# A change to a kernel

A Trainium2 kernel in raw Bass. Each change is traced through the code before it is run; then its result is given, and at the end why.

## The inputs

From the reference program:

~~~python
kernel_name = 'mk_hybrid_d1_jaxref_r4_68a8c7'
~~~

The reference program's inputs, by name, type and shape:

~~~text
L0_attn_a_x: float32 [8, 512, 256]
L0_attn_a_Wq: float32 [256, 256]
L0_attn_a_Wk: float32 [256, 256]
L0_attn_a_Wv: float32 [256, 256]
L0_attn_a_Wo: float32 [256, 256]
L0_attn_b_w_qkv: float32 [3072, 256]
L0_attn_b_w_out: float32 [256, 1024]
L0_attn_b_rel_bias: float32 [511, 16]
L0_ffn_Wg: float32 [256, 1]
L0_ffn_Wq: float32 [256, 256]
L0_ffn_Wk: float32 [256, 256]
L0_ffn_Wv: float32 [256, 256]
L0_ffn_Wo: float32 [256, 256]
~~~

## The kernel

This version passes the check below. Parts that the changes do not touch are left out, as marked.

~~~python
from contextlib import ExitStack
import concourse.bass as bass
from concourse import mybir
F32 = mybir.dt.float32
F32R = mybir.dt.float32r
BF16 = mybir.dt.bfloat16
ALU = mybir.AluOpType
ACT = mybir.ActivationFunctionType
P = 128
B, T, D = 8, 512, 256
NT, NC = T // P, D // P
H = 16
DH = D // H
DB = 64
CAP = T // 2
NS = CAP // P
GAP = 32
NG = H // 4
REL = 2 * 256 - 1
BAND = T + (NT - 1) * P
BANDS = 3
EPS = 1e-5
FAR = 1e30
SB = 4
CAUSAL, BIASED, FFN = "causal", "biased", "ffn"
LAYERS = (CAUSAL, FFN, BIASED, FFN)
class Ring:
    def __init__(self):
        self.n = 0
    def take(self):
        self.n += 1
        return self.n - 1
HELD = {CAUSAL: 4, BIASED: 3, FFN: 8}
AHEAD = {CAUSAL: 3, BIASED: 3, FFN: 6}
MASK_AHEAD = {CAUSAL: 2, FFN: 3}
NORM_LAG = {CAUSAL: 1, BIASED: 1, FFN: 3}
PT_HELD = {CAUSAL: 5, BIASED: 3, FFN: 6}
Q_HELD = {CAUSAL: 4, BIASED: 4, FFN: 8}
GROUP = {CAUSAL: 4, BIASED: 2, FFN: 4}
TURN_FIRST = (BIASED,)
NEXT_TURNS = (3, 5, 7, 9)
def layer_steps(l):
    for what, n in attention_steps(LAYERS[l]):
        yield what, n
        if l == len(LAYERS) - 1 and what == "scores" and n in NEXT_TURNS:
            yield "next_turn", NEXT_TURNS.index(n)
def attention_steps(layer):
    out = []
    ahead, lag, group = AHEAD[layer], NORM_LAG[layer], GROUP[layer]
    for n in range(H + ahead + 1):
        if layer is BIASED:
            if n == 0:
                out.append(("pair", 0))
            if n % 2 == 0 and n + 2 < H:
                out.append(("pair", n // 2 + 1))
        else:
            more = MASK_AHEAD[layer]
            for m in range(more + 1) if n == 0 else range(n + more, n + more + 1):
                if m < H:
                    out.append(("mask", m))
        h = n - ahead
        if 0 <= h < H and layer in TURN_FIRST:
            out.append(("turn", h))
        if n < H:
            out.append(("scores", n))
        if 0 <= n - lag < H:
            out.append(("norm", n - lag))
        if 0 <= h < H and layer not in TURN_FIRST:
            out.append(("turn", h))
        if h >= 1 and h % group == 0:
            out.append(("values", h // group - 1))
    return out
def hybrid_kernel(nc, x_in, wqk_a, wv_a, wo_a, w_b, wo_b, band_in, wg_f, wq_f, wk_f, wv_f, wo_f,
                  cos_in, sin_in, head_mask_in, out):
    with ExitStack() as ctx:
        def sb(name, shape, dt=F32):
            return ctx.enter_context(nc.sbuf_tensor(name, shape, dt))
        def sem(name):
            return ctx.enter_context(nc.semaphore(name))
# ... lines 80 to 94 left out
        before = sb("before", [P, P], BF16)
        ones = sb("ones", [P, P], BF16)
# ... lines 97 to 107 left out
        work = sb("work", [P, 8 * T])
# ... lines 109 to 118 left out
        PT = sb("PT", [P, 5 * 10 * P])
# ... lines 120 to 123 left out
        gate = sb("gate", [P, NT])
        gate_row = sb("gate_row", [P, T])
        rank = sb("rank", [P, NT])
        tie = sb("tie", [P, NT, P], BF16)
        logit_products = probs[:, 0:2 * T].rearrange("p (t d) -> p t d", d=D)
        xn_next = PT[:, 6 * T:8 * T].rearrange("p (t d) -> p t d", d=D)
        qk_next = PT[:, 8 * T:12 * T].rearrange("p (t n) -> p t n", t=NT)
        partner = probs[:, 8 * T:12 * T].rearrange("p (t n) -> p t n", t=NT)
        OTa = work[:, 0:NG * T].rearrange("p (g n) -> p g n", g=NG)
        OTb = work[:, :].rearrange("p (m n) -> p m n", m=8)
        OTf = work[:, 0:NG * CAP].rearrange("p (g n) -> p g n", g=NG)
        spread = work[:, 2 * T:4 * T].rearrange("p (s n) -> p s n", s=NS)
        pick = work[:, 4 * T:6 * T].rearrange("p (t n) -> p t n", t=NT)
        above = work[:, 6 * T:8 * T].bitcast(BF16).rearrange("p (t n) -> p t n", t=NT)
        of = work[:, 6 * T:7 * T].rearrange("p (s n) -> p s n", s=NS)
        xgT = work[:, 7 * T:8 * T].rearrange("p (c n) -> p c n", c=NC)
        Qm = Vb[:, :, :, :].rearrange("p r t n -> p r (t n)")
        KT = xn[:, :, :].rearrange("p (c t) d -> p c (t d)", c=2)
        Qmf = Vb[:, :, :, :].rearrange("p r (e u) n -> p (r e) (u n)", e=2)
        KTf = KT[:, 0, :].rearrange("p (c n) -> p c n", c=2)
        ps_s = ctx.enter_context(nc.psum_tensor("ps_s", [P, SB, T], F32))
        ps_t = ctx.enter_context(nc.psum_tensor("ps_t", [P, SB, T], F32))
        w_early = sem("w_early")
        w_late = sem("w_late")
        consts = sem("consts")
# ... lines 149 to 151 left out
        s_full = sem("s_full")
        s_used = sem("s_used")
        t_full = sem("t_full")
        t_used = sem("t_used")
# ... lines 156 to 166 left out
        exp_done = sem("exp_done")
        rtotal_done = sem("rtotal_done")
        norm_done = sem("norm_done")
        logit_done = sem("logit_done")
        sig_exp_done = sem("sig_exp_done")
        sig_sum_done = sem("sig_sum_done")
        gate_done = sem("gate_done")
        row_done = sem("row_done")
        above_done = sem("above_done")
        rank_done = sem("rank_done")
        pick_done = sem("pick_done")
        q_high_done = sem("q_high_done")
        k_high_done = sem("k_high_done")
        k_parts_done = sem("k_parts_done")
        band_loaded = [sem(f"band_loaded{i}") for i in range(BANDS)]
        batch_sems = range(s_full.num, band_loaded[-1].num + 1)
        NL = len(LAYERS)
        NHEADS = NL * H
        heads_before = [l * H for l in range(NL)]
        W_EARLY, W_LATE, CONSTS = 11 * 16, 2 * 16, 10
        def turned_by_vector(layer, k):
            return layer is FFN or layer is CAUSAL and k < 2
        s_ring, t_ring = Ring(), Ring()
        slots = {}
        for l, layer in enumerate(LAYERS):
            if layer is BIASED:
                slots[l, "xT"] = [t_ring.take() for _ in range(NC)]
            if l == NL - 1:
                slots["next", "xT"] = [t_ring.take() for _ in range(NC)]
                slots["next", "qk"] = [t_ring.take() for _ in range(NT)]
                slots["next", "v"] = [t_ring.take()]
# ... lines 198 to 205 left out
                slots[l, "v"] = s_ring.take()
            for what, n in layer_steps(l):
                if what == "next_turn":
                    slots["next", "qkT", n] = t_ring.take()
                if what == "pair":
                    slots[l, "pair", n] = s_ring.take(), t_ring.take(), t_ring.take()
                if what == "scores":
                    slots[l, "scores", n] = [s_ring.take() for _ in range(1 if layer is FFN else NT)]
                if what == "turn":
                    slots[l, "turn", n] = [("s", s_ring.take()) if turned_by_vector(layer, k) else ("t", t_ring.take())
                                           for k in range(1 if layer is FFN else NT)]
                if what == "values":
                    slots[l, "values", n] = s_ring.take()
            if layer is FFN:
                slots[l, "o"] = t_ring.take()
            slots[l, "y"] = [s_ring.take() for _ in range(NT // 2)]
        NSS, NTS = s_ring.n, t_ring.n
        assert NSS % SB == 0 and NTS % SB == 0, (NSS, NTS)
        ahead_ring = Ring()
# ... lines 225 to 229 left out
        norm_no = {"first": 0, 1: 0, 2: 1, "next": 2, 3: 3}
        def s_bank(n):
            return ps_s[:, n % SB, :]
        def t_bank(n):
            return ps_t[:, n % SB, :]
        def widths(layer):
            return {CAUSAL: [P * (q + 1) for q in range(NT)], BIASED: [T] * NT, FFN: [CAP] * NS}[layer]
        units_before = []
        n_units = 0
        for layer in LAYERS:
            units_before.append(n_units)
            n_units += H * len(widths(layer))
        def unit(l, h, q):
            w = widths(LAYERS[l])
            o = (h % HELD[LAYERS[l]]) * sum(w) + sum(w[:q])
            return probs[:, o:o + w[q]]
        def pt(l, h, k):
            layer = LAYERS[l]
            if layer is FFN:
                o = (h % PT_HELD[layer]) * NS * CAP + k * CAP
                return PT[:, o:o + CAP]
            if layer is BIASED:
                o = (h % PT_HELD[layer]) * NT * T + k * T
                return PT[:, o:o + T]
            starts = [0, 4 * P, 7 * P, 9 * P, 10 * P]
            o = (h % PT_HELD[layer]) * starts[-1] + starts[k]
            return PT[:, o:o + starts[k + 1] - starts[k]]
        mask_before = {l: sum(H for k in range(l) if LAYERS[k] is not BIASED) for l in range(NL)}
        NMASK = sum(H for k in LAYERS if k is not BIASED)
        ffn_no = {l: sum(1 for k in range(l) if LAYERS[k] is FFN) for l in range(NL)}
        NF = 2
        xv = x_in.rearrange("b (t p) d -> b p t d", p=P)
        ov = out.rearrange("b (t p) d -> b p t d", p=P)
        def s_slot(n):
            if n >= SB:
                nc.tensor.wait_ge(s_used, n - SB + 1)
            return s_bank(n)
        def t_slot(n):
            if n >= SB:
                nc.tensor.wait_ge(t_used, n - SB + 1)
            return t_bank(n)
        def product(o, pairs):
            for i, (w, r) in enumerate(pairs):
                last = nc.tensor.matmul(o, w, r, start=(i == 0), stop=(i == len(pairs) - 1))
            return last
        def moments(dve, which, src, i):
# ... lines 276 to 286 left out
            v.tensor_scalar(veps[:, 2 * i:2 * i + 2], mv[:, 2 * i:2 * i + 2, 1], EPS, None,
                            ALU.add).then_inc(veps_done, 1)
        def normalise(dve, which, src, dst, i):
            v = nc.vector
            tiles = range(2 * i, 2 * i + 2)
            k = 2 * norm_no[which] + i + 1
            dve.wait_ge(rstd_done, k)
            for t in tiles:
                last = v.tensor_scalar(dst[:, t, :], src[:, t, :], mv[:, t, 0:1], rstd[:, t:t + 1],
                                       ALU.subtract, ALU.mult)
            last.then_inc(xn_done, 1)
        def inverse_deviations(pool, which):
            for i in range(2):
                pool.wait_ge(veps_done, 2 * norm_no[which] + i + 1)
                nc.gpsimd.tensor_tensor(rstd[:, 2 * i:2 * i + 2], veps[:, 2 * i:2 * i + 2], pow_half[:, 0:2],
                                        ALU.pow).then_inc(rstd_done, 1)
        def transpose_input(pe, which, key, src):
            for i in range(2):
                pe.wait_ge(xn_done, 2 * norm_no[which] + i + 1)
                for c in range(NC):
                    n = slots[key, "xT"][c]
                    o = t_slot(n) if i == 0 else t_bank(n)
                    for t in range(2 * i, 2 * i + 2):
                        last = nc.tensor.transpose(o[:, t * P:(t + 1) * P], src[:, t, c * P:(c + 1) * P], ident[:])
                    if i == 1:
                        last.then_inc(t_full, 1)
        def move_input(act, key):
            for c in range(NC):
                act.wait_ge(t_full, slots[key, "xT"][c] + 1)
                nc.scalar.activation(xnT[:, c, :], t_bank(slots[key, "xT"][c]), ACT.Copy).then_inc(t_used, 1)
        def project_qk(pe, which, tiles):
            pe.wait_ge(t_used, slots[which, "xT"][-1] + 1)
            for t in tiles:
                product(t_slot(slots[which, "qk"][t]), [(xnT[:, c, t * P:(t + 1) * P], wqk[:, c, :])
                                                        for c in range(NC)]).then_inc(t_full, 1)
        def move_qk(act, which, tiles):
            for t in tiles:
                n = slots[which, "qk"][t]
                act.wait_ge(t_full, n + 1)
                nc.scalar.activation(qk_next[:, t, :], t_bank(n), ACT.Copy).then_inc(t_used, 1)
# ... lines 327 to 345 left out
        def add_partners(pool):
            for t in range(NT):
                pool.wait_ge(partner_done, t + 1)
                nc.gpsimd.tensor_tensor(qk_next[:, t, :], qk_next[:, t, :], partner[:, t, :],
                                        ALU.add).then_inc(rope_done, 1)
        def project_v(pe, which, i):
            o = t_slot(slots[which, "v"][i])
            for j in range(2):
                t = 2 * i + j
                last = product(o[:, j * D:(j + 1) * D], [(xnT[:, c, t * P:(t + 1) * P], wva[:, c, :]) for c in range(NC)])
            last.then_inc(t_full, 1)
        def move_v(act, which, i):
            n = slots[which, "v"][i]
            act.wait_ge(t_full, n + 1)
            nc.scalar.activation(Vpad[:, 2 * i:2 * i + 2, :, 0:DH],
                                 t_bank(n).rearrange("p (t h d) -> p t h d", t=2, h=H), ACT.Copy).then_inc(t_used, 1)
        def turn_qk(pe, which, c):
            o = t_slot(slots[which, "qkT", c])
            pe.wait_ge(rope_done, NT)
            for t in range(NT):
                last = nc.tensor.transpose(o[:, t * P:(t + 1) * P], qk_next[:, t, c * P:(c + 1) * P], ident[:])
            last.then_inc(t_full, 1)
        def move_turned(act, which, c):
            n = slots[which, "qkT", c]
            act.wait_ge(t_full, n + 1)
            nc.scalar.activation(QTa[:, c, :] if c < 2 else KTa[:, c - 2, :], t_bank(n), ACT.Copy).then_inc(t_used, 1)
        with nc.Block() as first:
            @first.sync
            def _(sp):
                sp.dma_start(xin[:], xv[0]).then_inc(x_loaded, 16)
                for dst, src in ((wqk, wqk_a), (cos_t, cos_in), (sin_t, sin_in), (wva, wv_a), (head_mask, head_mask_in),
                                 (woa, wo_a), (wg, wg_f), (wqf, wq_f), (wkf, wk_f), (wvf, wv_f), (wof, wo_f)):
                    sp.dma_start(dst[:], src).then_inc(w_early, 16)
                sp.dma_start(wb[:], w_b).then_inc(w_late, 16)
                sp.dma_start(wob[:], wo_b).then_inc(w_late, 16)
                sp.sem_inc(x_stored, 16)
                sp.wait_ge(w_early, W_EARLY)
            @first.gpsimd
            def _(pool):
                g = nc.gpsimd
                steps = [0]
                def then(ins):
                    steps[0] += 1
                    ins.then_inc(const_step, 1)
                    pool.wait_ge(const_step, steps[0])
# ... lines 391 to 405 left out
                for s in range(NS):
                    g.iota(slot_col[:, s:s + 1], pattern=[[1, 1]], base=P * s, channel_multiplier=1,
                           allow_small_or_imprecise_dtypes=True).then_inc(consts, 1)
                pool.wait_ge(consts, CONSTS)
        with nc.Block() as start:
            @start.vector
            def _(dve):
                dve.wait_ge(x_loaded, 16)
                for i in range(2):
                    moments(dve, "first", xin, i)
                for i in range(2):
                    normalise(dve, "first", xin, xn_next, i)
                rotate(dve, "first")
            @start.gpsimd
            def _(pool):
                inverse_deviations(pool, "first")
                add_partners(pool)
            @start.tensor
            def _(pe):
                transpose_input(pe, "first", "first", xn_next)
                project_qk(pe, "first", range(NT))
                for i in range(2):
                    project_v(pe, "first", i)
                for c in range(4):
                    turn_qk(pe, "first", c)
            @start.scalar
            def _(act):
                move_input(act, "first")
                move_qk(act, "first", range(NT))
                for i in range(2):
                    move_v(act, "first", i)
                for c in range(4):
                    move_turned(act, "first", c)
        nc.all_engine_barrier(sems_to_clear=batch_sems)
        with nc.Fori(0, B) as it:
            with nc.Block(no_gpsimd_drain=True) as block:
                @block.sync
                def _(sp):
                    def load_band(n):
                        sp.dma_start(band[:, n % BANDS, :], band_in[n]).then_inc(band_loaded[n % BANDS], 16)
                    for n in range(BANDS):
                        load_band(n)
                    sp.wait_ge(s_used, slots[0, "y"][-1] + 1)
                    sp.dma_start(xin[:], xv[(it + 1) % B]).then_inc(x_loaded, 16)
                    for n in range(BANDS, H):
                        sp.wait_ge(s_used, slots[LAYERS.index(BIASED), "scores", n - BANDS][-1] + 1)
                        load_band(n)
                    sp.wait_ge(x_done, 1)
                    sp.dma_start(ov[it], x[:]).then_inc(x_stored, 16)
                @block.gpsimd
                def _(pool):
                    g = nc.gpsimd
                    for l, layer in enumerate(LAYERS):
                        if l == NL - 1:
                            inverse_deviations(pool, "next")
                        if l > 0:
                            inverse_deviations(pool, l)
                        if l == NL - 1:
                            add_partners(pool)
                        for what, n in layer_steps(l):
                            if what == "mask":
                                if n == 0 and layer is FFN:
                                    pool.wait_ge(t_used, slots[l, "q"][1] + 1)
                                if n >= Q_HELD[layer]:
                                    pool.wait_ge(s_full, slots[l, "scores", n - Q_HELD[layer]][-1] + 1)
                                src = QTa[:, n // 8, :] if layer is CAUSAL else QTf[:, n // 8, :]
                                dst = Qm[:, n % 4, :] if layer is CAUSAL else Qmf[:, n % 8, :]
                                g.tensor_scalar(dst, src, head_mask[:, n % 8:n % 8 + 1], 1.0, ALU.mult,
                                                ALU.mult).then_inc(mask_done, 1)
                            if what == "pair":
                                pool.wait_ge(t_used, slots[l, "pair", n][1] + 1)
                                for e in range(2):
                                    g.tensor_scalar(Kparts[:, n % 2, e, 0, :], KT[:, e, :], 1.0, 1.0, ALU.mult,
                                                    ALU.mult).then_inc(k_high_done, 1)
                                for e in range(2):
                                    pool.wait_ge(k_high_done, 2 * n + e + 1)
                                    g.tensor_tensor(Kparts[:, n % 2, e, 1, :], KT[:, e, :],
                                                    Kparts[:, n % 2, e, 0, :].bitcast(F32),
                                                    ALU.subtract).then_inc(k_parts_done, 1)
                            if what == "norm":
                                h = n
                                pool.wait_ge(rtotal_done, heads_before[l] + h + 1)
                                for q in range(len(widths(layer))):
                                    last = g.tensor_scalar(unit(l, h, q), unit(l, h, q), rtotal[:, h % 8, q:q + 1], 1.0,
# ... lines 490 to 492 left out
                def _(act):
                    a = nc.scalar
                    def full(n):
                        act.wait_ge(t_full, n + 1)
                    def exps(l, h):
                        layer = LAYERS[l]
                        for q in range(len(widths(layer))):
                            slot = slots[l, "scores", h][0 if layer is FFN else q]
                            if layer is BIASED:
                                if q == 0:
                                    act.wait_ge(peak_done, h + 1)
                            elif layer is CAUSAL or q == 0:
                                act.wait_ge(s_used, slot + 1)
                            a.activation(unit(l, h, q), unit(l, h, q), ACT.Exp, bias=peak[:, h % 8, q:q + 1],
                                         scale=1.0 if layer is BIASED else -1.0,
                                         accum_out=total[:, h % 8, q:q + 1]).then_inc(exp_done, 1)
                    for l, layer in enumerate(LAYERS):
# ... lines 510 to 513 left out
                        if layer is FFN:
                            act.wait_ge(logit_done, ffn_no[l] + 1)
                            a.activation(gate[:], z[:], ACT.Exp, scale=-1.0).then_inc(sig_exp_done, 1)
                            if l == NL - 1:
                                move_qk(act, "next", range(NT))
                                move_v(act, "next", 0)
                            n = slots[l, "gather"]
                            full(n)
                            a.activation(xgT, t_bank(n).rearrange("p (c n) -> p c n", c=NC), ACT.Copy).then_inc(t_used, 1)
                            if l == NL - 1:
                                move_v(act, "next", 1)
                            for m in range(2):
                                n = slots[l, "q"][m]
                                full(n)
                                a.activation(QTf[:, m, :], t_bank(n)[:, 0:CAP], ACT.Copy,
                                             scale=-float(DH) ** -0.5).then_inc(t_used, 1)
                            n = slots[l, "k"]
                            full(n)
                            a.activation(KTf, t_bank(n).rearrange("p (c n) -> p c n", c=2), ACT.Copy).then_inc(t_used, 1)
                        for what, n in layer_steps(l):
                            if what == "pair":
# ... lines 535 to 538 left out
                                for e in range(2):
                                    for half in range(2):
                                        last = a.activation(KT[half * DB:(half + 1) * DB, e, :],
                                                            t_bank(ks)[e * DB:(e + 1) * DB, :], ACT.Copy)
                                last.then_inc(t_used, 1)
                                full(vs)
                                if n >= 4:
                                    act.wait_ge(s_full, slots[l, "values", n - 4] + 1)
                                a.activation(Vb[:, n % 4], t_bank(vs).rearrange("p (t n) -> p t n", t=NT),
                                             ACT.Copy).then_inc(t_used, 1)
                            if what == "next_turn":
                                move_turned(act, "next", n)
                            if what == "scores":
                                exps(l, n)
                            if what == "turn" and any(ring == "t" for ring, _ in slots[l, "turn", n]):
                                old = n - PT_HELD[layer]
                                if old >= 0:
                                    act.wait_ge(s_full, slots[l, "values", old // GROUP[layer]] + 1)
                                for k, (ring, m) in enumerate(slots[l, "turn", n]):
                                    if ring == "t":
                                        full(m)
                                        lo = k * P if layer is CAUSAL else 0
                                        a.activation(pt(l, n, k), t_bank(m)[:, lo:T], ACT.Copy).then_inc(t_used, 1)
                        if layer is FFN:
                            n = slots[l, "o"]
                            full(n)
                            a.activation(of, t_bank(n).rearrange("p (s n) -> p s n", s=NS), ACT.Copy).then_inc(t_used, 1)
                @block.vector
                def _(dve):
                    v = nc.vector
                    def full(n):
                        dve.wait_ge(s_full, n + 1)
                    def layer_norm(l, i):
                        normalise(dve, l, x, xn, i)
                        if LAYERS[l] is FFN:
                            dve.wait_ge(xn_done, 2 * norm_no[l] + i + 1)
                            for t in range(2 * i, 2 * i + 2):
                                last = v.tensor_tensor_reduce(out=logit_products[:, t, :], in0=xn[:, t, :], in1=wg[:],
                                                              scale=1.0, scalar=0.0, op0=ALU.mult, op1=ALU.add,
                                                              accum_out=z[:, t:t + 1])
                            if i == 1:
                                last.then_inc(logit_done, 1)
                    for l, layer in enumerate(LAYERS):
                        if layer is FFN:
                            f = ffn_no[l]
                            dve.wait_ge(sig_exp_done, f + 1)
                            v.tensor_scalar_add(z[:], gate[:], 1.0).then_inc(sig_sum_done, 1)
                            dve.wait_ge(sig_sum_done, f + 1)
                            v.reciprocal(gate[:], z[:]).then_inc(gate_done, 1)
                            n = slots[l, "row"]
                            full(n)
                            v.tensor_copy(gate_row[:], s_bank(n)).then_inc(s_used, 1)
                            dve.wait_ge(s_used, n + 1)
                            for t in range(NT):
                                own = slice(t * P, (t + 1) * P)
                                v.scalar_tensor_tensor(out=tie[:, t, :], in0=gate_row[:, own], scalar=gate[:, t:t + 1],
                                                       in1=before[:], op0=ALU.is_equal, op1=ALU.mult)
                            for t in range(NT):
                                last = v.tensor_scalar(above[:, t, 0:(t + 1) * P], gate_row[:, 0:(t + 1) * P],
                                                       gate[:, t:t + 1], None, ALU.is_lt)
                                if t < NT - 1:
                                    v.tensor_scalar(above[:, t, (t + 1) * P:T], gate_row[:, (t + 1) * P:T],
                                                    gate[:, t:t + 1], None, ALU.is_le)
                            last.then_inc(above_done, 1)
                            cn, rn = slots[l, "rank"]
                            full(cn)
                            v.tensor_copy(rank[:], s_bank(cn)[:, 0:NT]).then_inc(s_used, 1)
                            dve.wait_ge(s_used, cn + 1)
                            for t in range(NT):
                                last = v.tensor_scalar(pick[:, t, :], slot_row[:], rank[:, t:t + 1], None, ALU.is_equal)
                            last.then_inc(pick_done, 1)
                            full(rn)
                            for s in range(NS):
                                last = v.scalar_tensor_tensor(out=spread[:, s, :], in0=s_bank(rn),
                                                              scalar=slot_col[:, s:s + 1], in1=gate_row[:],
                                                              op0=ALU.is_equal, op1=ALU.mult)
                            last.then_inc(s_used, 1)
                            if l == NL - 1:
                                rotate(dve, "next")
                            n = slots[l, "v"]
                            full(n)
                            v.tensor_copy(Vf[:, :, :, 0:DH],
                                          s_bank(n).rearrange("p (t h d) -> p t h d", t=NS, h=H)).then_inc(s_used, 1)
                        def inverse(h):
                            dve.wait_ge(exp_done, units_before[l] + (h + 1) * len(widths(layer)))
                            w = len(widths(layer))
                            v.reciprocal(rtotal[:, h % 8, 0:w], total[:, h % 8, 0:w]).then_inc(rtotal_done, 1)
                        for what, n in layer_steps(l):
                            if what == "pair":
                                m = slots[l, "pair", n][0]
                                full(m)
                                for e in range(2):
                                    rows = slice(e * DB, (e + 1) * DB)
                                    v.tensor_scalar(Qparts[rows, (2 * n + e) % 4, :], s_bank(m)[rows, :], float(DB) ** -0.5,
                                                    None, ALU.mult).then_inc(q_high_done, 1)
                                for e in range(2):
                                    rows, others = slice(e * DB, (e + 1) * DB), slice((1 - e) * DB, (2 - e) * DB)
                                    dve.wait_ge(q_high_done, 2 * n + e + 1)
                                    last = v.scalar_tensor_tensor(out=Qparts[others, (2 * n + e) % 4, :],
                                                                  in0=s_bank(m)[rows, :], scalar=float(DB) ** -0.5,
                                                                  in1=Qparts[rows, (2 * n + e) % 4, :].bitcast(F32),
                                                                  op0=ALU.mult, op1=ALU.subtract)
                                last.then_inc(s_used, 1)
                            if what == "scores":
                                if n >= HELD[layer]:
                                    ring, m = slots[l, "turn", n - HELD[layer]][-1]
                                    dve.wait_ge(s_full if ring == "s" else t_full, m + 1)
                                if layer is BIASED:
                                    dve.wait_ge(band_loaded[n % BANDS], 16 * (n // BANDS + 1))
                                for q, w in enumerate(widths(layer)):
                                    m = slots[l, "scores", n][0 if layer is FFN else q]
                                    if layer is not FFN or q == 0:
                                        dve.wait_ge(s_full, m + 1)
                                    if layer is FFN:
                                        src, add = s_bank(m)[:, q * CAP:(q + 1) * CAP], hide[:, 0:CAP]
# ... lines 654 to 663 left out
                                    if layer is not FFN or q == NS - 1:
                                        last.then_inc(s_used, 1)
                                if layer is BIASED:
                                    dve.wait_ge(s_used, slots[l, "scores", n][-1] + 1)
                                    v.tensor_scalar(peak[:, n % 8, :], peak[:, n % 8, :], -1.0, None,
                                                    ALU.mult).then_inc(peak_done, 1)
                            if what == "norm":
                                inverse(n)
                            if what == "turn" and any(ring == "s" for ring, _ in slots[l, "turn", n]):
                                old = n - PT_HELD[layer]
                                if old >= 0:
                                    dve.wait_ge(s_full, slots[l, "values", old // GROUP[layer]] + 1)
                                for k, (ring, m) in enumerate(slots[l, "turn", n]):
                                    if ring == "s":
                                        full(m)
                                        if layer is FFN:
                                            o = (n % PT_HELD[layer]) * NS * CAP
                                            dst = PT[:, o:o + NS * CAP]
                                        else:
                                            dst = pt(l, n, k)
                                        lo = k * P if layer is CAUSAL else 0
                                        v.tensor_copy(dst, s_bank(m)[:, lo:T]).then_inc(s_used, 1)
                            if what == "values":
                                m = slots[l, "values", n]
                                full(m)
                                dst = {CAUSAL: OTa, BIASED: OTb, FFN: OTf}[layer][:, n, :]
                                v.tensor_copy(dst, s_bank(m)[:, 0:CAP if layer is FFN else T]).then_inc(s_used, 1)
                        if l == NL - 2:
                            dve.wait_ge(x_loaded, it * 16 + 32)
                            for i in range(2):
                                moments(dve, "next", xin, i)
                            for i in range(2):
                                normalise(dve, "next", xin, xn_next, i)
                        for i in range(NT // 2):
# ... lines 698 to 701 left out
                            last = v.tensor_tensor(x[:, 2 * i:2 * i + 2, :], (xin if l == 0 else x)[:, 2 * i:2 * i + 2, :],
                                                   s_bank(n).rearrange("p (t d) -> p t d", t=2), ALU.add)
                            last.then_inc(s_used, 1)
                            if l < NL - 1:
                                dve.wait_ge(s_used, n + 1)
                                moments(dve, l + 1, x, i)
                        if l < NL - 1:
                            for i in range(2):
                                layer_norm(l + 1, i)
                    dve.wait_ge(s_used, slots[NL - 1, "y"][-1] + 1)
                    dve.sem_inc(x_done, 1)
                @block.tensor
                def _(pe):
                    te = nc.tensor
                    def s_ready(n):
                        pe.wait_ge(s_used, n + 1)
                    def t_ready(n):
                        pe.wait_ge(t_used, n + 1)
                    for l, layer in enumerate(LAYERS):
                        if layer is BIASED:
# ... lines 722 to 726 left out
                        if layer is FFN:
                            f = ffn_no[l]
                            pe.wait_ge(gate_done, f + 1)
                            o = s_slot(slots[l, "row"])
                            for t in range(NT):
                                last = te.transpose(o[:, t * P:(t + 1) * P], gate[:, t:t + 1].to_broadcast([P, P]), ident[:])
                            last.then_inc(s_full, 1)
                            if l == NL - 1:
                                project_qk(pe, "next", range(2, NT))
                            pe.wait_ge(above_done, f + 1)
                            cn, rn = slots[l, "rank"]
                            o = s_slot(cn)
                            for i in range(NT):
                                own = slice(i * P, (i + 1) * P)
                                last = product(o[:, i:i + 1], [(tie[:, i, :], ones[:, 0:1])] +
                                               [(above[:, t, own], ones[:, 0:1]) for t in range(NT)])
                            last.then_inc(s_full, 1)
                            o = s_slot(rn)
                            for t in range(NT):
                                last = te.matmul(o, ones[:], above[:, t, :], start=(t == 0), stop=(t == NT - 1))
                                if t == 0:
                                    for i in range(NT):
                                        te.matmul(o[:, i * P:(i + 1) * P], ones[:], tie[:, i, :], start=False, stop=False)
                            last.then_inc(s_full, 1)
                            if l == NL - 1:
                                project_v(pe, "next", 0)
                            pe.wait_ge(pick_done, f + 1)
                            o = t_slot(slots[l, "gather"])
                            for c in range(NC):
                                last = product(o[:, c * CAP:(c + 1) * CAP], [(xn[:, t, c * P:(c + 1) * P], pick[:, t, :])
                                                                             for t in range(NT)])
                            last.then_inc(t_full, 1)
                            if l == NL - 1:
                                project_v(pe, "next", 1)
                            t_ready(slots[l, "gather"])
                            for m in range(2):
                                product(t_slot(slots[l, "q"][m])[:, 0:CAP],
                                        [(wqf[:, c, m * P:(m + 1) * P], xgT[:, c, :]) for c in range(NC)]).then_inc(t_full, 1)
                            o = t_slot(slots[l, "k"])
                            for m in range(2):
                                last = product(o[:, m * CAP:(m + 1) * CAP],
                                               [(wkf[:, c, m * P:(m + 1) * P], xgT[:, c, :]) for c in range(NC)])
                            last.then_inc(t_full, 1)
                            o = s_slot(slots[l, "v"])
                            for s in range(NS):
                                last = product(o[:, s * D:(s + 1) * D],
                                               [(xgT[:, c, s * P:(s + 1) * P], wvf[:, c, :]) for c in range(NC)])
                            last.then_inc(s_full, 1)
                            t_ready(slots[l, "k"])
                            s_ready(slots[l, "v"])
                        for what, n in layer_steps(l):
                            if what == "pair":
                                if n == 0:
                                    pe.wait_ge(w_late, W_LATE)
                                qs, ks, vs = slots[l, "pair", n]
                                product(t_slot(ks), [(wb[:, c, 1, n * P:(n + 1) * P], xnT[:, c, :])
                                                     for c in range(NC)]).then_inc(t_full, 1)
                                product(s_slot(qs), [(wb[:, c, 0, n * P:(n + 1) * P], xnT[:, c, :])
                                                     for c in range(NC)]).then_inc(s_full, 1)
                                o = t_slot(vs)
                                for t in range(NT):
# ... lines 788 to 793 left out
                            if what == "scores":
                                if layer is BIASED:
                                    s_ready(slots[l, "pair", n // 2][0])
                                    pe.wait_ge(k_parts_done, n + 1)
                                else:
                                    pe.wait_ge(mask_done, mask_before[l] + n + 1)
                                    keys = KTa[:, n // 8, :] if layer is CAUSAL else KTf[:, n // 8, :]
                                for q, w in enumerate(widths(layer)):
# ... lines 802 to 813 left out
                                    if layer is not FFN or q == NS - 1:
                                        last.then_inc(s_full, 1)
                            if what == "turn":
                                pe.wait_ge(norm_done, heads_before[l] + n + 1)
                                for k, (ring, m) in enumerate(slots[l, "turn", n]):
                                    o = s_slot(m) if ring == "s" else t_slot(m)
# ... lines 820 to 823 left out
                                    for q, i in blocks:
                                        at = (i * CAP if layer is FFN else 0) + q * P
                                        last = te.transpose(o[:, at:at + P], unit(l, n, q)[:, i * P:(i + 1) * P],
                                                            ident[:])
                                    last.then_inc(s_full if ring == "s" else t_full, 1)
                            if what == "values":
                                size = GROUP[layer]
                                heads = range(size * n, size * n + size)
                                for ring in "st":
                                    m = [m for r, m in slots[l, "turn", heads[-1]] if r == ring]
                                    if m:
                                        (s_ready if ring == "s" else t_ready)(m[-1])
                                m = slots[l, "values", n]
                                o = s_slot(m)
                                if layer is BIASED:
                                    t_ready(slots[l, "pair", n][2])
                                rows = P // size
                                for k in range(NS if layer is FFN else NT):
                                    for e, h in enumerate(heads):
                                        lo = k * P if layer is CAUSAL else 0
                                        hi = CAP if layer is FFN else T
                                        w = Vb[:, n % 4, k, e * DB:(e + 1) * DB] if layer is BIASED else (Vf if layer is FFN else Vpad)[:, k, h, :]
                                        last = te.matmul(o[e * rows:(e + 1) * rows, lo:hi], w, pt(l, h, k), start=(k == 0),
                                                         stop=(k == (NS if layer is FFN else NT) - 1))
                                last.then_inc(s_full, 1)
                        def sums(o, parts, count, before_last=None):
                            for k in range(count):
                                if k == count - 1 and before_last is not None:
                                    s_ready(before_last)
                                for j in range(2):
                                    w, r = parts(j, k)
                                    last = te.matmul(o[:, j * D:(j + 1) * D], w, r, start=(k == 0 and j == 0),
                                                     stop=(k == count - 1 and j == 1))
                            return last
# ... lines 858 to 864 left out
                        for i in range(NT // 2):
                            o = s_slot(slots[l, "y"][i])
                            def tokens(j):
                                return slice((2 * i + j) * P, (2 * i + j + 1) * P)
                            if layer is FFN:
                                last = sums(o, lambda j, s: (spread[:, s, tokens(j)], of[:, s, :]), NS)
                            else:
                                heads, w = (OTa, woa) if layer is CAUSAL else (OTb, wob)
                                last = sums(o, lambda j, g: (heads[:, g, tokens(j)], w[:, g, :]), groups,
                                            last_group if i == 0 else None)
                            last.then_inc(s_full, 1)
            nc.all_engine_barrier(sems_to_clear=batch_sems)
        with nc.Block() as end:
            @end.sync
            def _(sp):
                sp.wait_ge(x_stored, 16 * (B + 1))
                sp.wait_ge(x_loaded, 16 * (B + 1))
def kernel(L0_attn_a_x, L0_attn_a_Wq, L0_attn_a_Wk, L0_attn_a_Wv, L0_attn_a_Wo, L0_attn_b_w_qkv, L0_attn_b_w_out,
# ... lines 883 to 886 left out
    def chunks(w):
        w = np.asarray(w)
        return np.ascontiguousarray(w.reshape(-1, P, w.shape[-1]).transpose(1, 0, 2))
    def gapped(w):
        w = np.asarray(w)
        g = np.zeros((H, GAP, D), w.dtype)
        g[:, :DH] = w.reshape(H, DH, D)
        return chunks(g.reshape(H * GAP, D))
# ... lines 895 to 926 left out
    aps = [nc.dram_tensor(k, a.shape, mybir.dt.from_np(a.dtype), kind="ExternalInput").ap() for k, a in ins.items()]
    out = nc.dram_tensor("out", (B, T, D), F32, kind="ExternalOutput").ap()
# ... lines 929 to 932 left out
~~~

## The check

Each version is built for the chip and then run in the instruction-level simulator with its race detector on. The run must end, and the outputs must be finite and agree with the reference within bounds. A version can fail by a data race, a semaphore race, a deadlock, NaN or inf, wrong values, a read of memory that it has not written, or a refusal by the build. The simulator fills memory that was never written with NaN and refuses most reads of bytes that still belong to an earlier tile. The race detector takes semaphore waits and drains, with what follows from them, as order. Queue order serves between TensorE's matmuls and transposes, except in the row-tile case below; on another engine it does not order a compute instruction's write after an earlier compute instruction's read, whatever the distance. It also counts as data races, when nothing orders them, two engines on one PSUM bank and 32-partition quadrant, reads included; two matmuls from different row tiles of one tiling mode into one bank and quadrant; and two Pool instructions in which different Q7 cores both read or both write the same 16 partitions, the cores being counted from each operand's start partition. A wait on an engine's compute instruction covers its earlier compute instructions. Most reads of SBUF or PSUM bytes last written under another tensor's name are refused, padding included.

## Change 1, to the kernel above

~~~diff
--- before.py
+++ after.py
@@ -38,6 +38,7 @@
 Q_HELD = {CAUSAL: 4, BIASED: 4, FFN: 8}
 GROUP = {CAUSAL: 4, BIASED: 2, FFN: 4}
 TURN_FIRST = (BIASED,)
+SCALAR_TURNS = (13, 15)
 NEXT_TURNS = (3, 5, 7, 9)
 def layer_steps(l):
     for what, n in attention_steps(LAYERS[l]):
@@ -173,7 +174,7 @@
         gate_done = sem("gate_done")
         row_done = sem("row_done")
         above_done = sem("above_done")
-        rank_done = sem("rank_done")
+        last_above_done = sem("last_above_done")
         pick_done = sem("pick_done")
         q_high_done = sem("q_high_done")
         k_high_done = sem("k_high_done")
@@ -184,8 +185,8 @@
         NHEADS = NL * H
         heads_before = [l * H for l in range(NL)]
         W_EARLY, W_LATE, CONSTS = 11 * 16, 2 * 16, 10
-        def turned_by_vector(layer, k):
-            return layer is FFN or layer is CAUSAL and k < 2
+        def turned_by_vector(layer, h, k):
+            return layer is FFN and h not in SCALAR_TURNS or layer is CAUSAL and k < 2
         s_ring, t_ring = Ring(), Ring()
         slots = {}
         for l, layer in enumerate(LAYERS):
@@ -212,7 +213,7 @@
                 if what == "scores":
                     slots[l, "scores", n] = [s_ring.take() for _ in range(1 if layer is FFN else NT)]
                 if what == "turn":
-                    slots[l, "turn", n] = [("s", s_ring.take()) if turned_by_vector(layer, k) else ("t", t_ring.take())
+                    slots[l, "turn", n] = [("s", s_ring.take()) if turned_by_vector(layer, n, k) else ("t", t_ring.take())
                                            for k in range(1 if layer is FFN else NT)]
                 if what == "values":
                     slots[l, "values", n] = s_ring.take()
@@ -254,6 +255,11 @@
             starts = [0, 4 * P, 7 * P, 9 * P, 10 * P]
             o = (h % PT_HELD[layer]) * starts[-1] + starts[k]
             return PT[:, o:o + starts[k + 1] - starts[k]]
+        def turned(l, h, k):
+            if LAYERS[l] is FFN:
+                o = (h % PT_HELD[FFN]) * NS * CAP
+                return PT[:, o:o + NS * CAP]
+            return pt(l, h, k)
         mask_before = {l: sum(H for k in range(l) if LAYERS[k] is not BIASED) for l in range(NL)}
         NMASK = sum(H for k in LAYERS if k is not BIASED)
         ffn_no = {l: sum(1 for k in range(l) if LAYERS[k] is FFN) for l in range(NL)}
@@ -460,6 +466,10 @@
                             inverse_deviations(pool, "next")
                         if l > 0:
                             inverse_deviations(pool, l)
+                        if layer is FFN:
+                            pool.wait_ge(s_used, slots[l, "row"] + 1)
+                            g.tensor_tensor(above[:, NT - 1, :], gate_row[:], gate[:, NT - 1:NT].to_broadcast([P, T]),
+                                            ALU.is_lt).then_inc(last_above_done, 1)
                         if l == NL - 1:
                             add_partners(pool)
                         for what, n in layer_steps(l):
@@ -558,7 +568,7 @@
                                     if ring == "t":
                                         full(m)
                                         lo = k * P if layer is CAUSAL else 0
-                                        a.activation(pt(l, n, k), t_bank(m)[:, lo:T], ACT.Copy).then_inc(t_used, 1)
+                                        a.activation(turned(l, n, k), t_bank(m)[:, lo:T], ACT.Copy).then_inc(t_used, 1)
                         if layer is FFN:
                             n = slots[l, "o"]
                             full(n)
@@ -593,12 +603,11 @@
                                 own = slice(t * P, (t + 1) * P)
                                 v.scalar_tensor_tensor(out=tie[:, t, :], in0=gate_row[:, own], scalar=gate[:, t:t + 1],
                                                        in1=before[:], op0=ALU.is_equal, op1=ALU.mult)
-                            for t in range(NT):
-                                last = v.tensor_scalar(above[:, t, 0:(t + 1) * P], gate_row[:, 0:(t + 1) * P],
-                                                       gate[:, t:t + 1], None, ALU.is_lt)
-                                if t < NT - 1:
-                                    v.tensor_scalar(above[:, t, (t + 1) * P:T], gate_row[:, (t + 1) * P:T],
-                                                    gate[:, t:t + 1], None, ALU.is_le)
+                            for t in range(NT - 1):
+                                v.tensor_scalar(above[:, t, 0:(t + 1) * P], gate_row[:, 0:(t + 1) * P],
+                                                gate[:, t:t + 1], None, ALU.is_lt)
+                                last = v.tensor_scalar(above[:, t, (t + 1) * P:T], gate_row[:, (t + 1) * P:T],
+                                                       gate[:, t:t + 1], None, ALU.is_le)
                             last.then_inc(above_done, 1)
                             cn, rn = slots[l, "rank"]
                             full(cn)
@@ -676,13 +685,8 @@
                                 for k, (ring, m) in enumerate(slots[l, "turn", n]):
                                     if ring == "s":
                                         full(m)
-                                        if layer is FFN:
-                                            o = (n % PT_HELD[layer]) * NS * CAP
-                                            dst = PT[:, o:o + NS * CAP]
-                                        else:
-                                            dst = pt(l, n, k)
                                         lo = k * P if layer is CAUSAL else 0
-                                        v.tensor_copy(dst, s_bank(m)[:, lo:T]).then_inc(s_used, 1)
+                                        v.tensor_copy(turned(l, n, k), s_bank(m)[:, lo:T]).then_inc(s_used, 1)
                             if what == "values":
                                 m = slots[l, "values", n]
                                 full(m)
@@ -734,19 +738,13 @@
                             if l == NL - 1:
                                 project_qk(pe, "next", range(2, NT))
                             pe.wait_ge(above_done, f + 1)
+                            pe.wait_ge(last_above_done, f + 1)
                             cn, rn = slots[l, "rank"]
                             o = s_slot(cn)
                             for i in range(NT):
                                 own = slice(i * P, (i + 1) * P)
                                 last = product(o[:, i:i + 1], [(tie[:, i, :], ones[:, 0:1])] +
                                                [(above[:, t, own], ones[:, 0:1]) for t in range(NT)])
-                            last.then_inc(s_full, 1)
-                            o = s_slot(rn)
-                            for t in range(NT):
-                                last = te.matmul(o, ones[:], above[:, t, :], start=(t == 0), stop=(t == NT - 1))
-                                if t == 0:
-                                    for i in range(NT):
-                                        te.matmul(o[:, i * P:(i + 1) * P], ones[:], tie[:, i, :], start=False, stop=False)
                             last.then_inc(s_full, 1)
                             if l == NL - 1:
                                 project_v(pe, "next", 0)
@@ -756,6 +754,13 @@
                                 last = product(o[:, c * CAP:(c + 1) * CAP], [(xn[:, t, c * P:(c + 1) * P], pick[:, t, :])
                                                                              for t in range(NT)])
                             last.then_inc(t_full, 1)
+                            o = s_slot(rn)
+                            for t in range(NT):
+                                last = te.matmul(o, ones[:], above[:, t, :], start=(t == 0), stop=(t == NT - 1))
+                                if t == 0:
+                                    for i in range(NT):
+                                        te.matmul(o[:, i * P:(i + 1) * P], ones[:], tie[:, i, :], start=False, stop=False)
+                            last.then_inc(s_full, 1)
                             if l == NL - 1:
                                 project_v(pe, "next", 1)
                             t_ready(slots[l, "gather"])
@@ -773,7 +778,6 @@
                                                [(xgT[:, c, s * P:(s + 1) * P], wvf[:, c, :]) for c in range(NC)])
                             last.then_inc(s_full, 1)
                             t_ready(slots[l, "k"])
-                            s_ready(slots[l, "v"])
                         for what, n in layer_steps(l):
                             if what == "pair":
                                 if n == 0:
@@ -830,13 +834,15 @@
                                 size = GROUP[layer]
                                 heads = range(size * n, size * n + size)
                                 for ring in "st":
-                                    m = [m for r, m in slots[l, "turn", heads[-1]] if r == ring]
+                                    m = [m for h in heads for r, m in slots[l, "turn", h] if r == ring]
                                     if m:
                                         (s_ready if ring == "s" else t_ready)(m[-1])
                                 m = slots[l, "values", n]
                                 o = s_slot(m)
                                 if layer is BIASED:
                                     t_ready(slots[l, "pair", n][2])
+                                if layer is FFN and n == 0:
+                                    s_ready(slots[l, "v"])
                                 rows = P // size
                                 for k in range(NS if layer is FFN else NT):
                                     for e, h in enumerate(heads):
~~~

### Trace

1. Hunks in the diff's order.
   - `SCALAR_TURNS = (13, 15)`: a new constant.
   - Semaphore `rank_done` is renamed `last_above_done`, at the same place in the list.
   - `turned_by_vector` takes the head. FFN heads 13 and 15 take their turn bank from ring t instead of ring s.
   - `turned(l, h, k)` returns a 512-column PT slice for FFN and `pt` otherwise.
   - Pool: a new `tensor_tensor` writes `above[:, 3, :]` from `gate_row` and `gate`, and increments `last_above_done`.
   - ScalarE and VectorE turn copies now write to `turned(...)`.
   - VectorE: the loop that writes `above` stops at t = 2, and `above_done` follows the last of these writes.
   - TensorE: a wait on `last_above_done` is added. The product into bank `rn` moves from before the wait on `pick_done` to after the gather.
   - TensorE: `s_ready(slots[l, "v"])` moves to just before the first FFN values.
   - TensorE: the values wait takes the last turn of each ring over the whole group.

2. Do the ring counts still divide by SB = 4? Two heads in each of two FFN layers move, so NSS falls by 4 and NTS rises by 4. Both remainders stay 0, so the assert holds.

3. Are turns 13 and 15 consistent? `slots[l, "turn", 13]` becomes `[("t", m)]`. ScalarE enters on `any(ring == "t" ...)`. It waits for `old = 13 - 6 = 7`, values 7 // 4 = 1, then `full(m)`, and copies `t_bank(m)[:, 0:512]` to PT columns 512:1024 (13 % 6 = 1). Head 15 has old = 9 and values 2, and goes to slot 3, columns 1536:2048. TensorE writes blocks through `t_slot(m)` and increments t_full. VectorE skips those turns. The PT area for FFN ends at 6 × 512 = 6T, so `xn_next` at 6T:8T and `qk_next` at 8T:12T are untouched. The order of takes is that of `layer_steps`, which the engines also follow.

4. Does values group 3 wait for all four heads? Heads are 12..15. Ring s gives heads 12 and 14, so the wait is on 14. Ring t gives 13 and 15, so the wait is on 15. Each ring has one releasing engine in those turns, and its later release covers its earlier one. Groups 0 to 2 have only ring s. For CAUSAL the last entry is still that of the last head. The probs reuse wait, `slots[l, "turn", n - HELD]` with n ≤ 15 and HELD = 8, reaches at most head 7, still on s. This holds.

5. The new Pool instruction. It waits for `s_used` at `slots[l, "row"] + 1`, the increment on `v.tensor_copy(gate_row[:], s_bank(n))`. The write of `gate` by `v.reciprocal` is earlier on VectorE and also feeds the row transposes through `gate_done`. Both operands lie in SBUF, `gate[:, 3:4]` is broadcast to [128, 512], and the output is bf16 in SBUF, so no PSUM operand reaches Pool. The comparison `gate_row < gate` matches the removed one: for t = 3 the old `is_lt` range was 0:(3+1)*128 = 0:512, the whole row.

6. Could Pool's write of `above` hit older readers? In layer 3 the previous user of work columns 6T:8T is OTb, read by the TensorE y sums of layer 2. Those precede the row transposes on TensorE, whose `s_full` VectorE awaits before releasing row. The Pool wait therefore follows them. For layer 1 the previous iteration's users end at the all-engine barrier. Later rewrites of `gate` and `gate_row` in layer 3 follow `logit_done`, which follows normalise and its `rstd_done` from Pool, issued after the layer 1 comparison. Order holds.

7. Could Pool block? Before the new wait it has done `inverse_deviations(pool, l)`, which is all that normalise, logits, gate and row need from it. `add_partners` comes after and needs `rotate`, which VectorE runs after row. No cycle appears. `last_above_done` reaches 1 in layer 1 and 2 in layer 3 (f = 0, 1), and lies inside `batch_sems`. No printed line uses `rank_done`.

8. VectorE's shortened loop: t = 0, 1, 2 each write 0:(t+1)*128 and the rest up to 512. `last` is the `is_le` for t = 2, the final write, and its increment covers the tie writes too. TensorE waits for both semaphores before reading `tie` and `above`, so the producers are covered.

9. The moved `rn` product. Does VectorE need it before `pick_done`? VectorE does `full(cn)`, copies rank, writes `pick`, increments `pick_done`, and only then `full(rn)`. There is no cycle, and the s-ring order cn, rn, v is kept. TensorE's order is now: cn product, wait `pick_done`, gather with `last.then_inc(t_full, 1)`, then four matmuls reading `above[:, t, :]` for t = 0..3, then `s_full`.

10. Who may overwrite `above` meanwhile? `above = work[:, 6 * T:8 * T].bitcast(BF16)`, with 512 bf16 = 1024 bytes per t. In bytes of the row of `work`, above starts at 6 × 2048 = 12288, so t = 2 is 14336:15360 and t = 3 is 15360:16384. `xgT = work[:, 7 * T:8 * T]` starts at 7 × 2048 = 14336 and ends at 16384. It covers exactly t = 2 and t = 3.

11. ScalarE's write of xgT: `full(n)` with n = `slots[l, "gather"]`, then `a.activation(xgT, t_bank(n)..., ACT.Copy)`. Is any other wait after the `rn` matmuls? In layer 1 the earlier waits in the printed FFN part are `logit_done` and this t_full. The t_full increment sits on the last gather matmul, which precedes the `rn` matmuls. A wait on it covers earlier TensorE work only. Previously the `rn` reads were earlier; now they are later. The `s_full` increment after `rn` is awaited by VectorE, not by ScalarE before this copy.

12. Does TensorE queue order or layer 3 change that? TensorE's in-order matmuls say nothing about ScalarE. In layer 3 ScalarE does `move_qk` and `move_v` 0 first, and their banks were filled before the gather. `project_v(pe, "next", 1)` comes after `rn`, but its `move_v` is after the xgT copy. So in both layers the read of `above[:, 2:4, :]` and the ScalarE write are unordered. In layer 1, the first iteration, TensorE reads `above[:, 2, :]` and `above[:, 3, :]` while ScalarE may already write fp32 gathered values there. That is a data race on SBUF partitions 0..127.

13. Remaining place: `s_ready(slots[l, "v"])` before values 0. Vf is first read by those matmuls, so the wait precedes the read. The FFN score banks come through `s_slot` with its own waits, and the keys keep `t_ready(slots[l, "k"])`. `of` and spread are not moved: `spread` at 2T:4T is still written after `full(rn)`, and `of` at 6T:7T comes long after.

14. Weighing: the turns, the Pool comparison, the group waits and the v wait close. One fault stands: the `rn` product moved behind the increment that releases ScalarE to overwrite columns 7T:8T. It is unordered on every schedule and met in layer 1 of the first batch. Corrupted ranks in `rn` could also give wrong values, but the race detector would name the unordered pair first. The forecast is a data race.

Verdict before the run: it fails with a data race (chance of passing: 3 in 100).

### Result

The version was refused by the build.

~~~text
AssertionError: tensor_tensor on nc.gpsimd: is_lt with in0 dt.float32, in1 dt.float32 and out dt.bfloat16 has no Pool-engine datapath: with a floating-point out the Pool engine runs only pow, or add, subtract and mult on floating-point inputs (neuron-cc: NCC_IBIR766 "the Pool engine only supports pow/add/subtract/mult for float TensorTensor", or NCC_IXCG966 / NCC_IXCG083 when in0 is a 32- or 64-bit integer); use nc.vector.tensor_tensor
  line 935, in kernel: hybrid_kernel(nc, *aps, out)
  line 461, in hybrid_kernel: @block.gpsimd
  line 471, in _: g.tensor_tensor(above[:, NT - 1, :], gate_row[:], gate[:, NT - 1:NT].to_broadcast([P, T]),
~~~

## Trying a fix

The build stops at line 471: `g.tensor_tensor(above[:, NT - 1, :], ...)` asks Pool for `is_lt` with two float32 inputs and a bfloat16 output. The message allows Pool, with a floating-point output, only pow, add, subtract and mult. Change 1 added that line; step 5 checked its memories and values, not its operation. The repair must supply the same whole-row comparison in a form that its engine runs; VectorE already runs `is_lt` for the other tiles, so it takes this one and raises `last_above_done`. Behind the refusal stands the fault of steps 10 to 12: `xgT` overlays `above` for t = 2 and 3, which the moved `rn` matmuls read after the gather's `t_full`. A ScalarE wait on `rn`'s `s_full` orders the copy and keeps the new TensorE order.

~~~diff
--- before.py
+++ after.py
@@ -467,8 +467,4 @@
                         if l > 0:
                             inverse_deviations(pool, l)
-                        if layer is FFN:
-                            pool.wait_ge(s_used, slots[l, "row"] + 1)
-                            g.tensor_tensor(above[:, NT - 1, :], gate_row[:], gate[:, NT - 1:NT].to_broadcast([P, T]),
-                                            ALU.is_lt).then_inc(last_above_done, 1)
                         if l == NL - 1:
                             add_partners(pool)
@@ -530,4 +526,5 @@
                             n = slots[l, "gather"]
                             full(n)
+                            act.wait_ge(s_full, slots[l, "rank"][1] + 1)
                             a.activation(xgT, t_bank(n).rearrange("p (c n) -> p c n", c=NC), ACT.Copy).then_inc(t_used, 1)
                             if l == NL - 1:
@@ -610,4 +607,6 @@
                                                        gate[:, t:t + 1], None, ALU.is_le)
                             last.then_inc(above_done, 1)
+                            v.tensor_scalar(above[:, NT - 1, :], gate_row[:], gate[:, NT - 1:NT], None,
+                                            ALU.is_lt).then_inc(last_above_done, 1)
                             cn, rn = slots[l, "rank"]
                             full(cn)
~~~

VectorE runs the comparison in the form that passed before, so the refusal goes. ScalarE now waits for the last `rn` matmul before writing `xgT`. That matmul needs only banks and `above`, not the copy, so no cycle forms. The next `s_full` increment, for `v`, reads `xgT` and therefore follows the new wait. Both semaphores still count once per FFN layer. The remaining risk lies in the moved turns and left-out lines. Chance of passing: 88 in 100.

The patched version passed the check.

The run confirms that the build accepts the `is_lt` on VectorE and that the check passes; the patched version was not run on a chip. The refusal is cured, while Pool's share of the comparison is given up. The wait before `xgT` was not tested alone. It gives up overlap with the `rn` matmuls; `rn` before the gather would also give that order. "needs only banks and `above`" is false: those matmuls also read `tie` and `ones`, and follow `pick_done`.

## Why change 1 failed

The rule that decides the case comes from the build's message: whether Pool may run a `tensor_tensor` depends on the operation together with its dtypes, and it is judged while the Pool block is being built, before any wait or order matters. Before the change, every comparison that writes `above` was a `v.tensor_scalar` on VectorE, and the printed Pool `tensor_tensor` calls used only pow, add and subtract.

On a chip. The build refuses this version, so no program exists and nothing reaches a chip.

The trace in hindsight. Step 5 went wrong. It checked that both operands are in SBUF and that the comparison equals the removed one. It took for granted that Pool can run `ALU.is_lt` into a bf16 output. The other printed Pool `tensor_tensor` calls were a warning: they use only `ALU.pow`, `ALU.add` and `ALU.subtract`, while the comparisons were on VectorE. That does not prove the rule, but it marks the new pairing of operation, dtypes and engine as untested.

The race of steps 10 to 12 is a separate fault, which no run reported, because the build stopped first. The steps' reasoning holds in the code, and the patched version orders the two accesses with the ScalarE wait on `s_full`.

Step 14 repeated the error of step 5: it counted the Pool comparison as closed and called the race the one fault that stands. The forecast of a data race was therefore wrong, since the build refuses the version before any race can be found.

To carry over. When elementwise work moves from VectorE to a Pool `tensor_tensor`, check the operation together with its input and output dtypes against what Pool's `tensor_tensor` accepts, before tracing order; there a float32 `is_lt` into bf16 is refused.
